# A change to a kernel

A Trainium2 kernel in raw Bass. Each change is traced through the code before it is run; then its result is given, and at the end why.

## The inputs

From the reference program:

~~~python
kernel_name = 'mk_flamingo_gated_d2_seqx_r8_5a8bd6'
~~~

The reference program's inputs, by name, type and shape:

~~~text
x: float32 [2, 512, 128]
ctx_512: float32 [2, 77, 64]
g_xattn: float32 [2]
g_ffn: float32 [2]
L0_xattn_Wq: float32 [128, 1024]
L0_xattn_Wk: float32 [64, 1024]
L0_xattn_Wv: float32 [64, 1024]
L0_xattn_Wo: float32 [1024, 128]
L0_xattn_bo: float32 [128]
L0_ffn_w_gate: float32 [512, 128]
L0_ffn_w_up: float32 [512, 128]
L0_ffn_w_down: float32 [128, 512]
L1_xattn_ln1_g: float32 [128]
L1_xattn_ln1_b: float32 [128]
L1_xattn_ln2_g: float32 [128]
L1_xattn_ln2_b: float32 [128]
L1_xattn_a1_wq: float32 [16, 128, 32]
L1_xattn_a1_wk: float32 [16, 128, 32]
L1_xattn_a1_wv: float32 [16, 128, 32]
L1_xattn_a1_li1_w: float32 [512, 128]
L1_xattn_a1_li1_b: float32 [128]
L1_xattn_a1_lnx_g: float32 [128]
L1_xattn_a1_lnx_b: float32 [128]
L1_xattn_a1_lny_g: float32 [128]
L1_xattn_a1_lny_b: float32 [128]
L1_xattn_a1_ln3_g: float32 [128]
L1_xattn_a1_ln3_b: float32 [128]
L1_xattn_a1_li2_w: float32 [128, 512]
L1_xattn_a1_li2_b: float32 [512]
L1_xattn_a1_li3_w: float32 [512, 128]
L1_xattn_a1_li3_b: float32 [128]
L1_xattn_a2_wq: float32 [16, 128, 32]
L1_xattn_a2_wk: float32 [16, 64, 32]
L1_xattn_a2_wv: float32 [16, 64, 32]
L1_xattn_a2_li1_w: float32 [512, 128]
L1_xattn_a2_li1_b: float32 [128]
L1_xattn_a2_lnx_g: float32 [128]
L1_xattn_a2_lnx_b: float32 [128]
L1_xattn_a2_lny_g: float32 [64]
L1_xattn_a2_lny_b: float32 [64]
L1_xattn_a2_ln3_g: float32 [128]
L1_xattn_a2_ln3_b: float32 [128]
L1_xattn_a2_li2_w: float32 [128, 512]
L1_xattn_a2_li2_b: float32 [512]
L1_xattn_a2_li3_w: float32 [512, 128]
L1_xattn_a2_li3_b: float32 [128]
L1_ffn_Wr: float32 [8, 128]
L1_ffn_W1: float32 [8, 128, 512]
L1_ffn_b1: float32 [8, 512]
L1_ffn_W2: float32 [8, 512, 128]
L1_ffn_b2: float32 [8, 128]
~~~

## The kernel

This version passes the check below. Parts that the changes do not touch are left out, as marked.

~~~python
from contextlib import ExitStack
import numpy as np
import concourse.bass as bass
import concourse.mybir as mybir
from concourse.alu_op_type import AluOpType as ALU
F32 = mybir.dt.float32
F32R = mybir.dt.float32r
BF16 = mybir.dt.bfloat16
ACT = mybir.ActivationFunctionType
AX = mybir.AxisListType
P = 128
NB = 2
NT = 4
TOK = NT * P
M = 77
CD = 64
H = 16
HS = 80
NCH = H * HS // P
HID = 512
NF = HID // P
D0 = 64
D1 = 32
HG = P // D1
NG = H // HG
NSTEP = NG * NB
EARLY = 2
EPS = 1e-5
MAGIC = 1.5 * 2.0 ** 23
PT_SLOTS = 6
ROWS = ["bo", "ln1_g", "ln1_b", "a1_li1_b", "a1_li3_b", "ln2_g", "ln2_b", "a2_li1_b", "a2_li3_b", "b2"]
COLS = ["a1_lnx_g", "a1_lnx_b", "a1_lny_g", "a1_lny_b", "a1_ln3_g", "a1_ln3_b", "a1_li2_b",
        "a2_lnx_g", "a2_lnx_b", "a2_lny_g", "a2_lny_b", "a2_ln3_g", "a2_ln3_b", "a2_li2_b", "f1_b1"]
COL_WIDTH = {c: NF if c in ("a1_li2_b", "a2_li2_b", "f1_b1") else 1 for c in COLS}
COL_AT = {c: sum(COL_WIDTH[x] for x in COLS[:n]) for n, c in enumerate(COLS)}
NCOL = sum(COL_WIDTH.values())
NROW = len(ROWS) * P + 4
LN_ORDER = [("x", 0), ("x", 1), ("f0", 0), ("f0", 1), ("ln1", 0), ("a1", 0), ("ln1", 1), ("a1", 1),
            ("a1f", 0), ("a1f", 1), ("ln2", 0), ("a2", 0), ("ln2", 1), ("a2", 1), ("a2f", 0), ("a2f", 1),
            ("f1", 0), ("f1", 1)]
LN_TRANSPOSED = [(site, b) for site, b in LN_ORDER if site not in ("f0", "ln1", "ln2")]
FFNS = ["a1f", "a2f", "f1"]
CROSS = ["l0", "a2"]
def build(nc, x, ctx_in, w64, w128, wf0, wa1, wa2, wa2kv, wf1, rows, cols, out):
    with ExitStack() as st:
        def sb(name, shape, dt=F32):
            return st.enter_context(nc.sbuf_tensor(name, shape, dt))
        def sem(name):
            return st.enter_context(nc.semaphore(name))
        r = sb("r", [P, NB, NT, P])
        xn = sb("xn", [P, NB, NT, P])
# ... lines 52 to 65 left out
        FK = at["FK"].rearrange("p (b n) -> p b n", b=NB)
        FV = at["FV"].rearrange("p (b n) -> p b n", b=NB)
        VO = at["VO"].rearrange("p (b k c) -> p b k c", b=NB, k=NCH)
# ... lines 69 to 74 left out
        PT = arena[:, 0:PT_SLOTS * NT * TOK].rearrange("p (s j n) -> p s j n", s=PT_SLOTS, j=NT)
# ... lines 76 to 79 left out
        V = early[:, :].rearrange("p (t n) -> p t n", t=NB * NT)
# ... lines 81 to 85 left out
        hid = sb("hid", [P, NB, NF, TOK])
        h_in, sg = hid[:, 0, :, :], hid[:, 1, 0:2, :]
        hqb = hid[:, 1, 2:3, :].rearrange("p a n -> p (a n)").bitcast(BF16).rearrange("p (s n) -> p s n", s=2)
        hqT = hid[:, 1, 3:4, :].rearrange("p a n -> p (a n)").bitcast(BF16).rearrange("p (s n) -> p s n", s=2)
# ... lines 90 to 116 left out
        cstats, cmv, cvar, crstd = (sb("cstats", [M, NB, 6]), sb("cmv", [M, NB, 2]),
                                    sb("cvar", [M, NB]), sb("crstd", [M, NB]))
        tg = sb("tg", [P, 4])
        wsum, wmean, winv = sb("wsum", [P, 3]), sb("wmean", [P, 3]), sb("winv", [P, 3])
        amx, ainv = sb("amx", [P, NB, NT]), sb("ainv", [P, NB, NT])
        dg, du, dout = sb("dg", [P, NB, NT]), sb("du", [P, NB, NT]), sb("dout", [P, NB, NT])
        hmx, hinv = sb("hmx", [P, NB, NT]), sb("hinv", [P, NB, NT])
        nmx, den, rden = sb("nmx", [P, 4, 8]), sb("den", [P, 4, 8]), sb("rden", [P, 4, 8])
        nm1, den1 = sb("nm1", [P, 8, NT]), sb("den1", [P, 8, NT])
        rd1 = sb("rd1", [P, HG, NT])
        rdx = xn[:, 0, :, :].rearrange("p t (h d) -> p t h d", d=D1)
        RT = xn[:, 1, :, :].rearrange("p t n -> p (t n)")
        lg, le = sb("lg", [P, NB, NT, 8]), sb("le", [P, NB, NT, 8])
        lmx, lsum, pg = sb("lmx", [P, NB, NT]), sb("lsum", [P, NB, NT]), sb("pg", [P, NB, NT])
        ps = st.enter_context(nc.psum_tensor("ps", [P, 8, TOK], F32))
        BANKS = {"S0": 0, "S1": 1, "S2": 2, "S3": 3, "T0": 4, "T1": 5, "A": 6, "B": 7}
        def bank(res):
            return ps[:, BANKS[res], :]
        def pair(u):
            return ps[:, 2 * u:2 * u + 2, :]
        def bank16(res):
            return bank(res).bitcast(BF16)
# ... lines 139 to 144 left out
        act_step = sem("act_step")
        dve_step = sem("dve_step")
        var_ready, rstd_ready = sem("var_ready"), sem("rstd_ready")
        cvar_ready, crstd_ready = sem("cvar_ready"), sem("crstd_ready")
        xn_ready = sem("xn_ready")
        xnT_ready, ynT_ready = sem("xnT_ready"), sem("ynT_ready")
        gates_ready = sem("gates_ready")
        ctxT_ready, ctxn_ready = sem("ctxT_ready"), sem("ctxn_ready")
        proj_ready = sem("proj_ready")
        fold_dve, fold_act = sem("fold_dve"), sem("fold_act")
        vo_dve, vo_act = sem("vo_dve"), sem("vo_act")
        diag_zero, pads_zero = [sem("diag_zero_k"), sem("diag_zero_v")], sem("pads_zero")
        nmax_ready, exp_done, pn_ready = sem("nmax_ready"), sem("exp_done"), sem("pn_ready")
        ptc_act, ptc_dve, pvc_done = sem("ptc_act"), sem("ptc_dve"), sem("pvc_done")
        wsum_ready, ws_ready, wq_ready = sem("wsum_ready"), sem("ws_ready"), sem("wq_ready")
        xq_ready, xqT_ready = sem("xq_ready"), sem("xqT_ready")
        dg_ready, silu_ready = sem("dg_ready"), sem("silu_ready")
        xscale_ready, xround_ready, xclip_ready = sem("xscale_ready"), sem("xround_ready"), sem("xclip_ready")
        hscale_ready, hround_ready, hclip_ready = sem("hscale_ready"), sem("hround_ready"), sem("hclip_ready")
        hq_ready, hqT_ready = sem("hq_ready"), sem("hqT_ready")
        f0_done = sem("f0_done")
        hi_ready = sem("hi_ready")
        lo_ready = sem("lo_ready")
        stack_q, stack_k = [sem(f"stack_q{j}") for j in range(HG)], [sem(f"stack_k{j}") for j in range(HG)]
        first_stack = [sem(f"first_stack{j}") for j in range(EARLY)]
        V_act, V_dve = sem("V_act"), sem("V_dve")
        nm1_ready, exp1_done, masked = sem("nm1_ready"), sem("exp1_done"), sem("masked")
        pt_act, pt_dve, pv1_done = sem("pt_act"), sem("pt_dve"), sem("pv1_done")
        rdx_ready, RT_ready, OT_ready = sem("rdx_ready"), sem("RT_ready"), sem("OT_ready")
        gelu_done = sem("gelu_done")
        logits_ready, lexp_done = sem("logits_ready"), sem("lexp_done")
        out_ready, stored = sem("out_ready"), sem("stored")
        block = st.enter_context(nc.Block())
        fulls, frees = {k: 0 for k in BANKS}, {k: 0 for k in BANKS}
        last = {}
        where, filled_when, read_when = {}, {}, {}
        def claim(pe, res, key, read_by=None, filled_by=None):
            if res in last:
                pe.wait_ge(*last[res])
            if read_by is None:
                frees[res] += 1
                read_by = (bank_free[res], frees[res])
            if filled_by is None:
                fulls[res] += 1
                filled_by = (bank_full[res], fulls[res])
            where[key], filled_when[key], read_when[key], last[res] = res, filled_by, read_by, read_by
        def filled(ins, key):
            return ins.then_inc(filled_when[key][0], 1)
        def await_bank(eng, key):
            eng.wait_ge(*filled_when[key])
            return where[key]
        def release(ins, key):
            return ins.then_inc(read_when[key][0], 1)
        def nth(site, b):
            return LN_ORDER.index((site, b)) + 1
        def nthT(site, b):
            return LN_TRANSPOSED.index((site, b)) + 1
        def col(name, k=0, n=P):
            return cols_sb[0:n, COL_AT[name] + k:COL_AT[name] + k + 1]
        def row(name):
            n = ROWS.index(name) * P
            return rows_sb[:, n:n + P]
        def row4(name):
            return row(name).unsqueeze(1).to_broadcast([P, NT, P])
        def out_bank(site, b):
            return "AB"[(b + (site == "li1")) % 2]
        FOLD = {
# ... lines 212 to 220 left out
        def proj_groups(site):
            n = FOLD[site]["n"]
            return [range(k, min(k + 3, n)) for k in range(0, n, 3)]
        def fold_uses(site):
            f = FOLD[site]
            if f["per"] * NB * M <= TOK:
                return [(k, range(NB)) for k in range(f["n"])]
            return [(k, range(b, b + 1)) for k in range(f["n"]) for b in range(NB)]
        def diag_view(site, kv):
            return diag[kv].rearrange("p (k h b m) -> p k h b m", h=FOLD[site]["per"], b=NB, m=M)
        def folded(site, kv, k, bs, b, src):
            per = FOLD[site]["per"]
            src = src[:, 0:per * len(bs) * M].rearrange("p (h b m) -> p h b m", b=len(bs), m=M)
            dst = (FK, FV)[kv][:, b, :].rearrange("p (h s) -> p h s", s=HS)
            return dst[:, k * per:(k + 1) * per, 0:M], src[:, :, b - bs[0], :]
        VO_GROUPS = [range(k, min(k + 4, NCH)) for k in range(0, NCH, 4)]
# ... lines 237 to 249 left out
        def await_copies(eng, copies, site, part):
            for copier in ("dve", "act"):
                done = [c[1:] for k, c in copies.items() if k[:2] == (site, part) and c[0] == copier]
                if done:
                    eng.wait_ge(*done[-1])
        def proj_before(site, kv):
            first = kv == 0 if site == "l0" else kv == 1
            return sum(2 * n_proj[s] for s in CROSS[:CROSS.index(site)]) + (0 if first else n_proj[site])
        FFN_W = {
# ... lines 259 to 262 left out
        NU = NB * NT * 2
        def unit(i):
            return i // 8, i // 2 % 4, i % 2
        PIECES = [[(0, 0), (0, 1), (0, 2), (0, 3)], [(1, 1), (1, 2), (1, 3)], [(2, 2), (3, 2), (2, 3), (3, 3)]]
        LATE_VALUES = [0, 1, 6, 8]
        NHB = NB * H
        def projection(m):
            return "qk"[m % 2], m // 2 % NB, m // 4
        def next_projection(n):
            g, e = n // (NB * HG) + 1, n % (NB * HG) - 2
            return 4 * g + e if g < NG and 0 <= e < 4 else None
        def part(name, g):
            return first_halves[name] if g == 0 else halves[name]
        def halves_free(eng, m):
            if m // 4 >= 2:
                for stacked in stack_q if projection(m)[0] == "q" else stack_k:
                    eng.wait_ge(stacked, 16 * 4 * (m // 4))
        def head(n):
            k = n // HG
            return k, k % NB, k // NB, n % HG
        @block.tensor
        def _(pe):
            def transposes(key, res, src, n, width=P, parts=P):
                for t in range(n):
                    m = pe.transpose(bank(res)[0:width, t * parts:(t + 1) * parts], src(t), ident[0:parts, 0:parts])
                filled(m, key)
            def ln_transposes(site, b):
                res = "AB"[b]
                claim(pe, res, ("ln", site, b), read_by=(ynT_ready, b + 1) if site == "a1" else
                      (xnT_ready, nthT(site, b)))
                pe.wait_ge(xn_ready, nth(site, b))
                transposes(("ln", site, b), res, lambda t: xn[:, b, t, :], NT)
            def ctx_transposes(name, src):
                claim(pe, "T0", name, read_by=(ctxT_ready, 1 + (name == "ctxnT")))
                for b in range(NB):
                    m = pe.transpose(bank("T0")[0:CD, b * M:(b + 1) * M], src[:, b, :], ident[0:M, 0:M])
                filled(m, name)
            def project_context(site, kv):
                w = FOLD[site]["wv" if kv else "wk"]
                src = ctxT if site == "l0" else ctxnT
                for n, ks in enumerate(proj_groups(site)):
                    res = f"{'S' if site == 'l0' else 'T'}{n % 2}"
                    claim(pe, res, ("proj", site, kv, n), read_by=(proj_ready, proj_before(site, kv) + n + 1))
                    if n == 0:
                        pe.wait_ge(loaded["wa2kv" if site == "a2" else "wv" if kv else "wk"], 16)
                    for i, k in enumerate(ks):
                        m = pe.matmul(bank(res)[:, i * NB * M:(i + 1) * NB * M], w[:, k * P:(k + 1) * P],
                                      src[:, :], start=True, stop=True)
                    filled(m, ("proj", site, kv, n))
            def fold(site, kv):
                src = diag_view(site, kv)
                wx = FOLD[site]["wo" if kv else "wq"]
                for n, (k, bs) in enumerate(fold_uses(site)):
                    pe.wait_ge(proj_ready, proj_before(site, kv) + k // 3 + 1)
                    res = ("T0", "T1", "A")[n % 3]
                    claim(pe, res, ("fold", site, kv, n),
                          read_by=fold_copies[site, kv, n][1:])
                    filled(pe.matmul(bank(res)[:, 0:H // FOLD[site]["n"] * len(bs) * M], wx(k),
                                     src[:, k, :, bs[0]:bs[-1] + 1, :], start=True, stop=True),
                           ("fold", site, kv, n))
            def transpose_values(site):
                await_copies(pe, fold_copies, site, 1)
                pe.wait_ge(pads_zero, 6 * (CROSS.index(site) + 1))
                for n, ks in enumerate(VO_GROUPS):
                    for b in range(NB):
                        res = f"T{b}"
                        claim(pe, res, ("vo", site, b, n),
                              read_by=vo_copies[site, b, n][1:])
                        transposes(("vo", site, b, n), res,
                                   lambda i: FV[:, b, (ks[0] + i) * P:(ks[0] + i + 1) * P], len(ks))
            def cross(site):
# ... lines 334 to 337 left out
                for i in range(NU + 3):
# ... lines 339 to 356 left out
                    if 2 <= i < NU + 2:
                        j = i - 2
                        for res, chunks in (("T1", (0, 1, 2)), ("T0", (3, 4))):
                            claim(pe, res, ("pt", site, j, res),
                                  read_by=(ptc_act if res == "T0" else ptc_dve, s * NU + j + 1))
                            if res == "T1":
                                pe.wait_ge(pn_ready, s * NU + j + 1)
                            transposes(("pt", site, j, res), res,
                                       lambda q: Pc[:, j % 2, (chunks[0] + q) * P:(chunks[0] + q + 1) * P],
                                       len(chunks))
                    if i >= 3:
                        j = i - 3
                        b, t, half = unit(j)
                        pe.wait_ge(ptc_act, s * NU + j + 1)
                        pe.wait_ge(ptc_dve, s * NU + j + 1)
                        res = out_bank(site, b)
                        if j % (NU // NB) == 0:
# ... lines 374 to 403 left out
            def ffn_down(site, b):
                w2 = FFN_W[site][1]
                pe.wait_ge(gelu_done, FFNS.index(site) * NB + b + 1)
                res = out_bank(site, b)
                claim(pe, res, ("out", site, b))
                for t in range(NT):
                    for k in range(NF):
                        m = pe.matmul(bank(res)[:, t * P:(t + 1) * P], hid[:, b, k, t * P:(t + 1) * P],
                                      w2[:, k * P:(k + 1) * P], start=(k == 0), stop=(k == NF - 1))
                filled(m, ("out", site, b))
# ... lines 414 to 425 left out
            def gate_up(n):
                b, t = n // NT, n % NT
                if t == 0:
                    pe.wait_ge(xqT_ready, b + 1)
                for q in range(2):
                    res = f"S{2 * (n % 2) + q}"
                    claim(pe, res, ("gu", n, q), read_by=None if q else (silu_ready, n + 1))
                    filled(pe.matmul(bank(res), xqT[:, b, t * P:(t + 1) * P], wf0b[:, q, :], start=True, stop=True),
                           ("gu", n, q))
            def xq_transposes(b):
                pe.wait_ge(xq_ready, b + 1)
                claim(pe, "T0", ("xq", b), read_by=(xqT_ready, b + 1))
                for t in range(NT):
                    m = pe.transpose(bank16("T0")[:, t * P:(t + 1) * P], xqb[:, b, t * P:(t + 1) * P], identb[:, :])
                filled(m, ("xq", b))
# ... lines 441 to 468 left out
            def project(m):
                which, b, g = projection(m)
                if which == "q":
                    pe.wait_ge(xnT_ready, nthT("a1", b))
                else:
                    pe.wait_ge(ynT_ready, b + 1)
                w, src = (wa1_sb[:, 0, :], xnT) if which == "q" else (wa1_sb[:, 1, :], ynT)
                res = ("S0", "S2", "A", "B")[m] if m < 4 else "B"
                claim(pe, res, ("qk", m), read_by=(lo_ready, m + 1))
                filled(pe.matmul(bank(res), w[:, g * P:(g + 1) * P], src[:, b, :], start=True, stop=True), ("qk", m))
            def scores(n, u):
                k, b, g, j = head(n)
                if u == 0:
                    if n < EARLY:
                        pe.wait_ge(first_stack[n], 16 * 8)
                    elif n % (NB * HG) < HG or HG <= n < HG + EARLY:
                        pe.wait_ge(stack_q[n % HG], 16 * 4 * (n // (NB * HG) + 1))
                        pe.wait_ge(stack_k[n % HG], 16 * 4 * (n // (NB * HG) + 1))
                for i in range(2 * u, 2 * u + 2):
                    claim(pe, f"S{i}", ("s1", n, i), read_by=(exp1_done, NT * n + i + 1))
                    filled(pe.matmul(bank(f"S{i}"), Qs[:, j, b, i * P:(i + 1) * P], Ks[:, j, b, :],
                                     start=True, stop=True), ("s1", n, i))
            turn = [0]
            def next_T():
                turn[0] += 1
                return f"T{turn[0] % 2}"
            def p_transposes(n, piece):
                res = next_T()
                blocks = PIECES[piece]
                pe.wait_ge(masked, NT * n + max(i for i, _ in blocks) + 1)
                claim(pe, res, ("p1", n, piece),
                      read_by=((pt_act, n + 1), (pt_dve, 2 * n + 1), (pt_dve, 2 * n + 2))[piece])
                transposes(("p1", n, piece), res,
                           lambda q: pring[:, n % 2, blocks[q][0], blocks[q][1] * P:(blocks[q][1] + 1) * P],
                           len(blocks))
# ... lines 504 to 522 left out
            def sums_transposes(k):
                pe.wait_ge(rdx_ready, k + 1)
                res = next_T()
                claim(pe, res, ("rt", k), read_by=(RT_ready, k + 1))
                transposes(("rt", k), res, lambda t: rdx[:, t, :, :].rearrange("p h d -> p (h d)"), NT)
            def project_values(t, res):
                pe.wait_ge(ynT_ready, t // NT + 1)
                claim(pe, res, ("v", t), read_by=((V_act, V_dve)[t % 2], t // 2 + 1))
                filled(pe.matmul(bank(res), ynT[:, t // NT, t % NT * P:(t % NT + 1) * P], wa1_sb[:, 2, :],
                                 start=True, stop=True), ("v", t))
# ... lines 533 to 539 left out
            def li1(b):
                pe.wait_ge(OT_ready, NSTEP - 1 + b)
                res = out_bank("li1", b)
                claim(pe, res, ("out", "li1", b))
                for t in range(NT):
                    for g in range(NG):
                        m = pe.matmul(bank(res)[:, t * P:(t + 1) * P], hid[:, b, g, t * P:(t + 1) * P],
                                      wa1_sb[:, 3, g * P:(g + 1) * P], start=(g == 0), stop=(g == NG - 1))
                filled(m, ("out", "li1", b))
# ... lines 549 to 616 left out
            def stack_up(name, g, j, b0, b1, done):
                stack, halves_of = {"q": (Qs, "hhll"), "k": (Ks, "hlhl")}[name]
                for c in range(4):
                    src = part(name + halves_of[c], g)
                    sp.dma_start(stack[c * D1:(c + 1) * D1, j, b0:b1, :].bitcast(F32),
                                 src[j * D1:(j + 1) * D1, b0:b1, :].bitcast(F32)).then_inc(done, 16)
# ... lines 623 to 647 left out
            def zero_diag(kv):
                pool.memset(diag[kv], 0.0).then_inc(diag_zero[kv], 1)
            def zero_pads(site):
                for f in (FK, FV):
                    for b in range(NB):
                        pads = f[:, b, :].rearrange("p (h s) -> p h s", s=HS)[:, :, M:HS]
                        pool.memset(pads, 0.0).then_inc(pads_zero, 1)
                await_bank(pool, ("fold", site, 0, n_fold[site] - 1))
                for s in range(2):
                    pads = Pc[:, s, :].rearrange("p (h s) -> p h s", s=HS)[:, :, M:HS]
                    pool.memset(pads, 0.0).then_inc(pads_zero, 1)
            def power(*sites, batches=range(NB)):
                for site, b in LN_ORDER:
                    if site in sites and b in batches:
                        pool.wait_ge(var_ready, nth(site, b))
                        pool.tensor_tensor(rstd[:, b, :], var[:, b, :], minus_half[:, :], ALU.pow)\
                            .then_inc(rstd_ready, 1)
# ... lines 665 to 688 left out
        def _(act):
            steps = [0]
            def settle(ins):
                steps[0] += 1
                ins.then_inc(act_step, 1)
                act.wait_ge(act_step, steps[0])
            preloads = [0]
            def preload(function):
                act.wait_ge(pool_consts, 5)
                act.activation(unread[:, preloads[0]:preloads[0] + 1], minus_half[:, 0:1], function)
                preloads[0] += 1
            def ln_evac(site, b, names=None, dst=None, last=True):
                key = ("ln", site, b)
                res = await_bank(act, key)
                dst = xnT if dst is None else dst
                if names:
                    ins = act.activation(dst[:, b, :], bank(res), ACT.Identity, bias=col(names[1]),
# ... lines 706 to 725 left out
            def fold(site, kv):
                f = FOLD[site]
                for n, (k, bs) in enumerate(fold_uses(site)):
                    if fold_copies[site, kv, n][0] == "act":
                        key = ("fold", site, kv, n)
                        res = await_bank(act, key)
                        for b in bs:
                            dst, src = folded(site, kv, k, bs, b, bank(res))
                            ins = act.activation(dst, src, ACT.Copy, scale=f["scale"] if kv == 0 else 1.0)
                        release(ins, key)
            def transpose_values(site):
                for n, ks in enumerate(VO_GROUPS):
                    for b in range(NB):
                        if vo_copies[site, b, n][0] == "act":
                            key = ("vo", site, b, n)
                            res = await_bank(act, key)
                            release(act.activation(VO[:, b, ks[0]:ks[-1] + 1, :].rearrange("p k n -> p (k n)"),
                                                   bank(res)[:, 0:len(ks) * P], ACT.Copy), key)
            def round_x(b):
                act.wait_ge(xscale_ready, b + 1)
                for t in range(NT):
                    ins = act.activation(xn[:, b, t, :], xn[:, b, t, :], ACT.Copy, bias=MAGIC,
                                         scale=ainv[:, b, t:t + 1])
                ins.then_inc(xround_ready, 1)
            def x_to_bf16(b):
                act.wait_ge(xclip_ready, b + 1)
                act.activation(xqb[:, b, :].rearrange("p (t n) -> p t n", t=NT), xn[:, b, :, :], ACT.Copy,
                               bias=-MAGIC).then_inc(xq_ready, 1)
            def xq_evac(b):
                await_bank(act, ("xq", b))
                release(act.activation(xqT[:, b, :], bank16("T0")[:, 0:TOK], ACT.Copy), ("xq", b))
            def cross(site):
                s = CROSS.index(site)
                act.wait_ge(pads_zero, 6 * (s + 1))
                for i in range(NU + 2):
                    if i >= 2:
                        j = i - 2
                        if s * NU + j >= 4:
                            act.wait_ge(pvc_done, s * NU + j - 3)
                        key = ("pt", site, j, "T0")
                        await_bank(act, key)
                        ins = act.activation(PTc[:, j % 4, 3:5, :].rearrange("p k n -> p (k n)"),
                                             bank("T0")[:, 0:2 * P], ACT.Copy)
                        release(ins, key)
                    if i < NU:
                        act.wait_ge(nmax_ready, s * NU + i + 1)
                        for h in range(8):
                            key = ("sc", site, i, h // 4)
# ... lines 774 to 779 left out
                    if site == "l0" and i == 1:
# ... lines 781 to 783 left out
                        release(act.activation(ctxnT[:, :], bank("T0")[0:CD, 0:NB * M], ACT.Identity,
                                               bias=col("a2_lny_b", n=CD), scale=col("a2_lny_g", n=CD)),
                                "ctxnT")
                    if site == "l0" and i == NU:
                        round_x(0)
                    if site == "a2" and i == 3:
                        ln_evac("a2", 1, ("a2_lnx_g", "a2_lnx_b"))
                    if site == "a2" and i == NU:
                        ln_evac("a2f", 0, ("a2_ln3_g", "a2_ln3_b"))
            def gelu(site, b, names=None):
                for k in range(NF):
                    if k == 2 and b == 0:
                        ln_evac(site, 1, names)
                    key = ("up", site, b, k)
                    res = await_bank(act, key)
                    release(act.activation(hid[:, b, k, :], bank(res), ACT.Gelu, bias=col(FFN_W[site][2], k)), key)
# ... lines 800 to 806 left out
            act.wait_ge(loaded["rows"], 16)
            act.activation(tg[:, :], rows_sb[:, len(ROWS) * P:NROW], ACT.Tanh).then_inc(gates_ready, 1)
            cross("l0")
            def silu(n):
                b, t = n // NT, n % NT
                act.wait_ge(dg_ready, b + 1)
                res = await_bank(act, ("gu", n, 0))
                if n >= 2:
                    act.wait_ge(*read_when["gu", n - 2, 1])
                release(act.activation(sg[:, n % 2, :], bank(res), ACT.Silu, scale=dg[:, b, t:t + 1]),
                        ("gu", n, 0))
            x_to_bf16(0)
            preload(ACT.Silu)
            xq_evac(0)
            silu(0)
            silu(1)
            for n in range(NB * NT + 2):
                if 1 <= n < NB * NT - 1:
                    silu(n + 1)
                if 1 <= n <= NB * NT:
                    j = n - 1
                    act.wait_ge(hscale_ready, j + 1)
                    act.activation(h_in[:, j % 4, :], h_in[:, j % 4, :], ACT.Copy, bias=MAGIC,
                                   scale=hinv[:, j // NT, j % NT:j % NT + 1]).then_inc(hround_ready, 1)
                if n >= 2:
                    j = n - 2
                    act.wait_ge(hclip_ready, j + 1)
                    if j >= 2:
                        await_bank(act, ("hq", j - 2))
                    act.activation(hqb[:, j % 2, :], h_in[:, j % 4, :], ACT.Copy, bias=-MAGIC).then_inc(hq_ready, 1)
                if n == 0:
                    round_x(1)
                if n == 1:
                    x_to_bf16(1)
                    xq_evac(1)
            def high_half(m):
                which, b, g = projection(m)
                halves_free(act, m)
                res = await_bank(act, ("qk", m))
                act.activation(part(which + "h", g)[:, b, :], bank(res), ACT.Copy,
                               scale=float(D1) ** -0.5 if which == "q" else 1.0).then_inc(hi_ready, 1)
            def sums_across(k):
                res = await_bank(act, ("rt", k))
                release(act.activation(RT[:, :], bank(res), ACT.Copy), ("rt", k))
            def copy_values(t):
                key = ("v", t)
                res = await_bank(act, key)
                release(act.activation(V[:, t, :], bank(res), ACT.Copy), key)
# ... lines 855 to 895 left out
            cross("a2")
            for site, names in (("a2f", ("a2_ln3_g", "a2_ln3_b")), ("f1", None)):
                if site == "a2f":
                    preload(ACT.Gelu)
# ... lines 900 to 908 left out
        def _(dve):
            steps = [0]
            def did(ins):
                steps[0] += 1
                ins.then_inc(dve_step, 1)
                return ins
            freed = []
            def read_out(ins, key):
                freed.append(read_when[key])
                release(ins, key)
            def settle():
                dve.wait_ge(dve_step, steps[0])
                while freed:
                    dve.wait_ge(*freed.pop(0))
            def ln_stats(site, b, src):
                for t in range(NT):
                    did(dve.bn_stats(stats[:, b, t, :], src[:, b, t, :]))
                settle()
                for t in range(NT):
                    did(dve.bn_aggr(mv[:, b, t, :], stats[:, b, t, :]))
                settle()
                scale, offset = (1.0 + EPS, EPS * EPS) if site == "ln1" else (1.0, EPS)
                dve.tensor_scalar(var[:, b, :], mv[:, b, :, 1], scale, offset, ALU.mult, ALU.add)\
                    .then_inc(var_ready, 1)
            def ln_norm(site, b, src, affine=None, dst=None):
                dve.wait_ge(rstd_ready, nth(site, b))
                if affine is None:
                    for t in range(NT):
                        ins = dve.tensor_scalar(xn[:, b, t, :], src[:, b, t, :], mv[:, b, t, 0:1],
                                                rstd[:, b, t:t + 1], ALU.subtract, ALU.mult)
                else:
                    for t in range(NT):
                        did(dve.scalar_tensor_tensor(dst[:, b, t, :], src[:, b, t, :], mv[:, b, t, 0:1],
                                                     row(affine[0]), ALU.subtract, ALU.mult))
                    settle()
                    for t in range(NT):
                        ins = dve.scalar_tensor_tensor(dst[:, b, t, :], dst[:, b, t, :], rstd[:, b, t:t + 1],
                                                       row(affine[1]), ALU.mult, ALU.add)
                ins.then_inc(xn_ready, 1)
                dve.wait_ge(xn_ready, nth(site, b))
            def ln(site, src, affine=None, dst=None):
                for b in range(NB):
                    ln_stats(site, b, src)
                for b in range(NB):
                    ln_norm(site, b, src, affine, dst)
            def fold(site, kv):
                f = FOLD[site]
                for n, (k, bs) in enumerate(fold_uses(site)):
                    if fold_copies[site, kv, n][0] == "dve":
                        key = ("fold", site, kv, n)
                        res = await_bank(dve, key)
                        for b in bs:
                            dst, src = folded(site, kv, k, bs, b, bank(res))
                            ins = dve.tensor_scalar(dst, src, f["scale"] if kv == 0 else 1.0, None, ALU.mult)
                        release(ins, key)
            def transpose_values(site):
                for n, ks in enumerate(VO_GROUPS):
                    for b in range(NB):
                        if vo_copies[site, b, n][0] == "dve":
                            key = ("vo", site, b, n)
                            res = await_bank(dve, key)
                            release(dve.tensor_copy(VO[:, b, ks[0]:ks[-1] + 1, :].rearrange("p k n -> p (k n)"),
                                                    bank(res)[:, 0:len(ks) * P]), key)
            def mean_weights():
                await_bank(dve, "wsum")
                read_out(dve.tensor_scalar(wmean[:, :], bank("B")[:, 0:3], 1.0 / (P * HID), 1e-5, ALU.mult, ALU.max),
                         "wsum")
                settle()
                did(dve.reciprocal(winv[:, :], wmean[:, :]))
                settle()
            def ternary(q):
                tmp = wq_f[:, q % 2, :]
                did(dve.tensor_scalar(tmp, wf0_sb[:, q, :], winv[:, q:q + 1], MAGIC, ALU.mult, ALU.add))
                settle()
                did(dve.tensor_scalar(tmp, tmp, MAGIC + 1.0, MAGIC - 1.0, ALU.min, ALU.max))
                settle()
                dve.tensor_scalar(wf0b[:, q, :], tmp, MAGIC, None, ALU.subtract).then_inc(wq_ready, 1)
            def cross(site):
                s = CROSS.index(site)
                for i in range(NU + 2):
                    j = i - 2
                    if j >= 0:
                        dve.wait_ge(exp_done, s * NU + j + 1)
                        did(dve.reciprocal(rden[:, j % 4, :], den[:, j % 4, :]))
                        settle()
                        pv = Pc[:, j % 2, :].rearrange("p (h s) -> p h s", s=HS)[:, :, 0:M]
                        dve.tensor_tensor(pv, pv, rden[:, j % 4, :].unsqueeze(2).to_broadcast([P, 8, M]),
                                          ALU.mult).then_inc(pn_ready, 1)
                    if i < NU:
                        for q in range(2):
                            await_bank(dve, ("sc", site, i, q))
                        src = pair(i % 2)[:, :, 0:4 * HS].rearrange("p q (h s) -> p q h s", s=HS)[:, :, :, 0:M]
                        dve.tensor_reduce(nmx[:, i % 4, :].rearrange("p (q h) -> p q h", q=2), src, AX.X, ALU.max,
                                          negate=True).then_inc(nmax_ready, 1)
                    if j >= 0:
                        if s * NU + j >= 4:
                            dve.wait_ge(pvc_done, s * NU + j - 3)
                        key = ("pt", site, j, "T1")
                        await_bank(dve, key)
                        ins = dve.tensor_copy(PTc[:, j % 4, 0:3, :].rearrange("p k n -> p (k n)"),
                                              bank("T1")[:, 0:3 * P])
                        release(ins, key)
                    if site == "a2" and i == 12:
                        add_to_xb(0, "a2")
                    if site == "a2" and i == 13:
                        ln_stats("a2f", 0, xo)
                    if site == "a2" and i == 14:
                        ln_norm("a2f", 0, xo)
                    if site == "l0" and i == 12:
                        l0_out(0)
                    if site == "l0" and i == 13:
                        ln_stats("f0", 0, r)
                    if site == "l0" and i == 14:
                        ln_norm("f0", 0, r)
                    if site == "l0" and i == 15:
                        scale_x(0)
                    if site == "l0" and i == NU + 1:
                        clip_x(0)
                    if site == "a2" and i == 0:
                        ln_norm("ln2", 1, xo, ("ln2_g", "ln2_b"), x1)
                    if site == "a2" and i == 1:
                        ln_stats("a2", 1, x1)
                    if site == "a2" and i == 2:
                        ln_norm("a2", 1, x1)
                    if site == "a2" and i in (4, 5):
                        did(dve.tensor_tensor(xb[:, i - 4, :, :], x1[:, i - 4, :, :], row4("a2_li1_b"), ALU.add))
                    if site == "l0" and i == 1:
                        fold("l0", 1)
                        transpose_values("l0")
                        dve.wait_ge(loaded["wf0"], 16)
                        dve.tensor_reduce(wsum[:, :], wf0_sb, AX.X, ALU.add,
                                          apply_absolute_value=True).then_inc(wsum_ready, 1)
                    if site == "l0" and i == 4:
# ... lines 1042 to 1044 left out
                    if site == "l0" and i in (9, 11):
                        b = (i - 9) // 2
                        dve.wait_ge(loaded["rows"], 16)
                        dve.wait_ge(gates_ready, 1)
                        did(dve.scalar_tensor_tensor(r[:, b, :, :], row4("bo"), tg[:, 0:1], r[:, b, :, :],
                                                     ALU.mult, ALU.add))
            def out4(site, b):
                key = ("out", site, b)
                return bank(await_bank(dve, key)).rearrange("p (t n) -> p t n", t=NT), key
            def add_to_xb(b, out_of):
                src, key = out4(out_of, b)
                read_out(dve.tensor_tensor(xo[:, b, :, :], src, xb[:, b, :, :], ALU.add), key)
                settle()
            def ln_both(site, before, src):
                before(0)
                ln_stats(site, 0, src)
                before(1)
                ln_norm(site, 0, src)
                ln_stats(site, 1, src)
                ln_norm(site, 1, src)
            def bias_and_residual(name):
                for b in range(NB):
                    did(dve.tensor_tensor(xb[:, b, :, :], x1[:, b, :, :], row4(name), ALU.add))
                settle()
                for b in range(NB):
                    did(dve.tensor_tensor(xb[:, b, :, :], xb[:, b, :, :], xo[:, b, :, :], ALU.add))
                settle()
            def l0_out(b):
                settle()
                src, key = out4("l0", b)
                read_out(dve.scalar_tensor_tensor(r[:, b, :, :], src, tg[:, 0:1], r[:, b, :, :],
                                                  ALU.mult, ALU.add), key)
                settle()
            def scale_x(b):
                did(dve.tensor_reduce(amx[:, b, :], xn[:, b, :, :], AX.X, ALU.max, apply_absolute_value=True))
                settle()
                did(dve.tensor_scalar(amx[:, b, :], amx[:, b, :], 1e-5, None, ALU.max))
                settle()
                did(dve.reciprocal(ainv[:, b, :], amx[:, b, :]))
                dve.tensor_scalar(dg[:, b, :], amx[:, b, :], wmean[:, 0:1], 1.0 / 127.0, ALU.mult, ALU.mult)\
                    .then_inc(dg_ready, 1)
                did(dve.tensor_scalar(du[:, b, :], amx[:, b, :], wmean[:, 1:2], 1.0 / 127.0, ALU.mult, ALU.mult))
                settle()
                dve.tensor_scalar(ainv[:, b, :], ainv[:, b, :], 127.0, None, ALU.mult).then_inc(xscale_ready, 1)
            def clip_x(b):
                dve.wait_ge(xround_ready, b + 1)
                dve.tensor_scalar(xn[:, b, :, :], xn[:, b, :, :], MAGIC + 127.0, MAGIC - 128.0, ALU.min, ALU.max)\
                    .then_inc(xclip_ready, 1)
            def f0_out(b):
                did(dve.tensor_scalar(dout[:, b, :], hmx[:, b, :], wmean[:, 2:3], 1.0 / 127.0, ALU.mult, ALU.mult))
                settle()
                did(dve.tensor_scalar(dout[:, b, :], dout[:, b, :], tg[:, 2:3], None, ALU.mult))
                settle()
                src, key = out4("f0", b)
                for t in range(NT):
                    ins = dve.scalar_tensor_tensor(r[:, b, t, :], src[:, t, :], dout[:, b, t:t + 1],
                                                   r[:, b, t, :], ALU.mult, ALU.add)
                read_out(ins, key)
                settle()
            dve.wait_ge(loaded["ctx"], 16)
            for b in range(NB):
                did(dve.bn_stats(cstats[:, b, :], ctx_sb[:, b, :]))
            settle()
            for b in range(NB):
                did(dve.bn_aggr(cmv[:, b, :], cstats[:, b, :]))
            settle()
            dve.tensor_scalar(cvar[:, :], cmv[:, :, 1], EPS, None, ALU.add).then_inc(cvar_ready, 1)
            dve.wait_ge(loaded["x"], 16)
            ln("x", r)
            dve.wait_ge(crstd_ready, 1)
            for b in range(NB):
                ins = dve.tensor_scalar(ctxn[:, b, :], ctx_sb[:, b, :], cmv[:, b, 0:1], crstd[:, b:b + 1],
                                        ALU.subtract, ALU.mult)
            ins.then_inc(ctxn_ready, 1)
            fold("l0", 0)
            cross("l0")
            l0_out(1)
            ln_stats("f0", 1, r)
            for n in range(NB * NT + 3):
                if n < NB * NT:
                    b, t = n // NT, n % NT
                    res = await_bank(dve, ("gu", n, 1))
                    dve.wait_ge(silu_ready, n + 1)
                    if n >= 4:
                        dve.wait_ge(hq_ready, n - 3)
                    read_out(dve.scalar_tensor_tensor(h_in[:, n % 4, :], bank(res), du[:, b, t:t + 1],
                                                      sg[:, n % 2, :], ALU.mult, ALU.mult), ("gu", n, 1))
                if 1 <= n <= NB * NT:
                    bj, tj = (n - 1) // NT, (n - 1) % NT
                    if n == 1:
                        settle()
                    did(dve.tensor_scalar(hmx[:, bj, tj:tj + 1], hmx[:, bj, tj:tj + 1], 1e-5, None, ALU.max))
                settle()
                if n < NB * NT:
                    did(dve.tensor_reduce(hmx[:, b, t:t + 1], h_in[:, n % 4, :], AX.X, ALU.max,
                                          apply_absolute_value=True))
                if 1 <= n <= NB * NT:
                    did(dve.reciprocal(hinv[:, bj, tj:tj + 1], hmx[:, bj, tj:tj + 1]))
                    settle()
                    dve.tensor_scalar(hinv[:, bj, tj:tj + 1], hinv[:, bj, tj:tj + 1], 127.0, None, ALU.mult)\
                        .then_inc(hscale_ready, 1)
                if 2 <= n < NB * NT + 2:
                    j = n - 2
                    dve.wait_ge(hround_ready, j + 1)
                    dve.tensor_scalar(h_in[:, j % 4, :], h_in[:, j % 4, :], MAGIC + 127.0, MAGIC - 128.0,
                                      ALU.min, ALU.max).then_inc(hclip_ready, 1)
                if n >= 3:
                    j = n - 3
                    if j >= 2:
                        dve.wait_ge(f0_done, j - 1)
                    res = await_bank(dve, ("hq", j))
                    release(dve.tensor_copy(hqT[:, j % 2, :], bank16(res)[:, 0:HID]), ("hq", j))
                if n == 0:
                    ln_norm("f0", 1, r)
                    scale_x(1)
                if n == 1:
                    clip_x(1)
                if n == NB * NT:
                    f0_out(0)
                if n == NB * NT + 1:
                    ln_stats("ln1", 0, r)
                if n == NB * NT + 2:
                    ln_norm("ln1", 0, r, ("ln1_g", "ln1_b"), x1)
            def low_half(m):
                which, b, g = projection(m)
                scale = float(D1) ** -0.5 if which == "q" else 1.0
                dve.wait_ge(hi_ready, m + 1)
                halves_free(dve, m)
                res = await_bank(dve, ("qk", m))
                ins = dve.scalar_tensor_tensor(part(which + "l", g)[:, b, :], bank(res), scale,
                                               part(which + "h", g)[:, b, :].bitcast(F32), ALU.mult, ALU.subtract)
                release(ins, ("qk", m))
            def copy_values(t):
                key = ("v", t)
                res = await_bank(dve, key)
                release(dve.tensor_copy(V[:, t, :], bank(res)), key)
# ... lines 1181 to 1193 left out
            def pt_copy(n, piece):
                key = ("p1", n, piece)
                res = await_bank(dve, key)
                if n >= PT_SLOTS:
                    dve.wait_ge(pv1_done, (n - PT_SLOTS) // HG + 1)
                slot = n % PT_SLOTS
                if piece == 1:
                    dst, src = PT[:, slot, 1:NT, P:2 * P], bank(res)[:, 0:3 * P].rearrange("p (j n) -> p j n", j=3)
                else:
                    dst, src = PT[:, slot, 2:4, 2 * P:4 * P], bank(res).rearrange("p (j n) -> p j n", j=2)
                release(dve.tensor_copy(dst, src), key)
            def inverse_sums(k):
                dve.wait_ge(exp1_done, NT * HG * (k + 1))
                j0 = HG * k % 8
                did(dve.reciprocal(rd1[:, :, :], den1[:, j0:j0 + HG, :]))
                settle()
                dve.tensor_copy(rdx[:, :, :, :], rd1[:, :, :].rearrange("p h t -> p t h").unsqueeze(3)
                                .to_broadcast([P, NT, HG, D1])).then_inc(rdx_ready, 1)
            def normalise(k):
                b, g = k % NB, k // NB
                dve.wait_ge(RT_ready, k + 1)
                if k == 0:
                    for stacked in stack_q + stack_k:
                        dve.wait_ge(stacked, 16 * 4)
                await_bank(dve, ("o1", k))
                release(dve.tensor_tensor(hid[:, b, g, :], bank("A"), RT[:, :], ALU.mult),
                        ("o1", k))
            for n in range(NHB + 4):
                for u in range(2):
                    if n < NHB:
                        for i in range(2 * u, 2 * u + 2):
                            await_bank(dve, ("s1", n, i))
                        dve.tensor_reduce(nm1[:, n % 8, 2 * u:2 * u + 2], pair(u), AX.X, ALU.max,
                                          negate=True).then_inc(nm1_ready, 1)
                    if u == 1 and next_projection(n):
# ... lines 1229 to 1268 left out
            def a2_out(b):
                src, key = out4("a2f", b)
                read_out(dve.scalar_tensor_tensor(r[:, b, :, :], src, tg[:, 1:2], r[:, b, :, :], ALU.mult, ALU.add),
                         key)
                settle()
# ... lines 1274 to 1302 left out
def kernel(**inp):
# ... lines 1304 to 1306 left out
    E = 7
    def chunks(w):
        return w.reshape(-1, P, w.shape[1]).transpose(1, 0, 2)
    def heads(w):
        return w.transpose(1, 0, 2).reshape(w.shape[1], -1)
    def tall(v):
        v = v if v.size % P == 0 else np.concatenate([v, np.zeros(P - v.size, v.dtype)])
        return v.reshape(-1, P).T
# ... lines 1315 to 1340 left out
    for name, v in data.items():
        arrays["in_" + name] = np.ascontiguousarray(v)
        args[name] = nc.dram_tensor("in_" + name, v.shape, mybir.dt.from_np(v.dtype), kind="ExternalInput").ap()
    args["out"] = nc.dram_tensor("out_0", (P, NB, NT, P), F32, kind="ExternalOutput").ap()
# ... lines 1345 to 1348 left out
~~~

## The check

Each version is built for the chip and then run in the instruction-level simulator with its race detector on. The run must end, and the outputs must be finite and agree with the reference within bounds. A version can fail by a data race, a semaphore race, a deadlock, NaN or inf, wrong values, a read of memory that it has not written, or a refusal by the build. The simulator fills memory that was never written with NaN and refuses most reads of bytes that still belong to an earlier tile. The race detector takes semaphore waits and drains, with what follows from them, as order. Queue order serves between TensorE's matmuls and transposes, except in the row-tile case below; on another engine it does not order a compute instruction's write after an earlier compute instruction's read, whatever the distance. It also counts as data races, when nothing orders them, two engines on one PSUM bank and 32-partition quadrant, reads included; two matmuls from different row tiles of one tiling mode into one bank and quadrant; and two Pool instructions in which different Q7 cores both read or both write the same 16 partitions, the cores being counted from each operand's start partition. A wait on an engine's compute instruction covers its earlier compute instructions. Most reads of SBUF or PSUM bytes last written under another tensor's name are refused, padding included.

## Change 1, to the kernel above

~~~diff
--- before.py
+++ after.py
@@ -159,8 +159,8 @@
         wsum_ready, ws_ready, wq_ready = sem("wsum_ready"), sem("ws_ready"), sem("wq_ready")
         xq_ready, xqT_ready = sem("xq_ready"), sem("xqT_ready")
         dg_ready, silu_ready = sem("dg_ready"), sem("silu_ready")
-        xscale_ready, xround_ready, xclip_ready = sem("xscale_ready"), sem("xround_ready"), sem("xclip_ready")
-        hscale_ready, hround_ready, hclip_ready = sem("hscale_ready"), sem("hround_ready"), sem("hclip_ready")
+        xscale_ready, xround_ready = sem("xscale_ready"), sem("xround_ready")
+        hscale_ready, hround_ready = sem("hscale_ready"), sem("hround_ready")
         hq_ready, hqT_ready = sem("hq_ready"), sem("hqT_ready")
         f0_done = sem("f0_done")
         hi_ready = sem("hi_ready")
@@ -748,7 +748,7 @@
                                          scale=ainv[:, b, t:t + 1])
                 ins.then_inc(xround_ready, 1)
             def x_to_bf16(b):
-                act.wait_ge(xclip_ready, b + 1)
+                act.wait_ge(xround_ready, b + 1)
                 act.activation(xqb[:, b, :].rearrange("p (t n) -> p t n", t=NT), xn[:, b, :, :], ACT.Copy,
                                bias=-MAGIC).then_inc(xq_ready, 1)
             def xq_evac(b):
@@ -830,7 +830,7 @@
                                    scale=hinv[:, j // NT, j % NT:j % NT + 1]).then_inc(hround_ready, 1)
                 if n >= 2:
                     j = n - 2
-                    act.wait_ge(hclip_ready, j + 1)
+                    act.wait_ge(hround_ready, j + 1)
                     if j >= 2:
                         await_bank(act, ("hq", j - 2))
                     act.activation(hqb[:, j % 2, :], h_in[:, j % 4, :], ACT.Copy, bias=-MAGIC).then_inc(hq_ready, 1)
@@ -1022,8 +1022,6 @@
                         ln_norm("f0", 0, r)
                     if site == "l0" and i == 15:
                         scale_x(0)
-                    if site == "l0" and i == NU + 1:
-                        clip_x(0)
                     if site == "a2" and i == 0:
                         ln_norm("ln2", 1, xo, ("ln2_g", "ln2_b"), x1)
                     if site == "a2" and i == 1:
@@ -1078,22 +1076,13 @@
             def scale_x(b):
                 did(dve.tensor_reduce(amx[:, b, :], xn[:, b, :, :], AX.X, ALU.max, apply_absolute_value=True))
                 settle()
-                did(dve.tensor_scalar(amx[:, b, :], amx[:, b, :], 1e-5, None, ALU.max))
-                settle()
-                did(dve.reciprocal(ainv[:, b, :], amx[:, b, :]))
-                dve.tensor_scalar(dg[:, b, :], amx[:, b, :], wmean[:, 0:1], 1.0 / 127.0, ALU.mult, ALU.mult)\
-                    .then_inc(dg_ready, 1)
-                did(dve.tensor_scalar(du[:, b, :], amx[:, b, :], wmean[:, 1:2], 1.0 / 127.0, ALU.mult, ALU.mult))
-                settle()
-                dve.tensor_scalar(ainv[:, b, :], ainv[:, b, :], 127.0, None, ALU.mult).then_inc(xscale_ready, 1)
-            def clip_x(b):
-                dve.wait_ge(xround_ready, b + 1)
-                dve.tensor_scalar(xn[:, b, :, :], xn[:, b, :, :], MAGIC + 127.0, MAGIC - 128.0, ALU.min, ALU.max)\
-                    .then_inc(xclip_ready, 1)
+                did(dve.tensor_scalar(amx[:, b, :], amx[:, b, :], 1e-5, 1.0 / 127.0, ALU.max, ALU.mult))
+                settle()
+                dve.reciprocal(ainv[:, b, :], amx[:, b, :]).then_inc(xscale_ready, 1)
+                dve.tensor_scalar(dg[:, b, :], amx[:, b, :], wmean[:, 0:1], None, ALU.mult).then_inc(dg_ready, 1)
+                did(dve.tensor_scalar(du[:, b, :], amx[:, b, :], wmean[:, 1:2], None, ALU.mult))
             def f0_out(b):
-                did(dve.tensor_scalar(dout[:, b, :], hmx[:, b, :], wmean[:, 2:3], 1.0 / 127.0, ALU.mult, ALU.mult))
-                settle()
-                did(dve.tensor_scalar(dout[:, b, :], dout[:, b, :], tg[:, 2:3], None, ALU.mult))
+                did(dve.tensor_scalar(dout[:, b, :], hmx[:, b, :], wmean[:, 2:3], tg[:, 2:3], ALU.mult, ALU.mult))
                 settle()
                 src, key = out4("f0", b)
                 for t in range(NT):
@@ -1133,21 +1122,14 @@
                     bj, tj = (n - 1) // NT, (n - 1) % NT
                     if n == 1:
                         settle()
-                    did(dve.tensor_scalar(hmx[:, bj, tj:tj + 1], hmx[:, bj, tj:tj + 1], 1e-5, None, ALU.max))
+                    did(dve.tensor_scalar(hmx[:, bj, tj:tj + 1], hmx[:, bj, tj:tj + 1], 1e-5, 1.0 / 127.0,
+                                          ALU.max, ALU.mult))
                 settle()
                 if n < NB * NT:
                     did(dve.tensor_reduce(hmx[:, b, t:t + 1], h_in[:, n % 4, :], AX.X, ALU.max,
                                           apply_absolute_value=True))
                 if 1 <= n <= NB * NT:
-                    did(dve.reciprocal(hinv[:, bj, tj:tj + 1], hmx[:, bj, tj:tj + 1]))
-                    settle()
-                    dve.tensor_scalar(hinv[:, bj, tj:tj + 1], hinv[:, bj, tj:tj + 1], 127.0, None, ALU.mult)\
-                        .then_inc(hscale_ready, 1)
-                if 2 <= n < NB * NT + 2:
-                    j = n - 2
-                    dve.wait_ge(hround_ready, j + 1)
-                    dve.tensor_scalar(h_in[:, j % 4, :], h_in[:, j % 4, :], MAGIC + 127.0, MAGIC - 128.0,
-                                      ALU.min, ALU.max).then_inc(hclip_ready, 1)
+                    dve.reciprocal(hinv[:, bj, tj:tj + 1], hmx[:, bj, tj:tj + 1]).then_inc(hscale_ready, 1)
                 if n >= 3:
                     j = n - 3
                     if j >= 2:
@@ -1157,8 +1139,6 @@
                 if n == 0:
                     ln_norm("f0", 1, r)
                     scale_x(1)
-                if n == 1:
-                    clip_x(1)
                 if n == NB * NT:
                     f0_out(0)
                 if n == NB * NT + 1:
~~~

### Trace

**Step 1, the hunks in order.**
- Semaphores `xclip_ready` and `hclip_ready` are dropped.
- `x_to_bf16(b)` waits `xround_ready` instead of `xclip_ready`. It touches `xn` and `xqb`.
- The ACT loop's conversion waits `hround_ready, j + 1` instead of `hclip_ready`. It touches `h_in` and `hqb`.
- The call of `clip_x(0)` in DVE `cross` goes.
- `scale_x` folds 1/127 into `amx`. `xscale_ready` moves to the reciprocal, `dg` and `du` lose a factor, the settle after `du` goes and `clip_x` goes.
- `f0_out` merges two multiplies into one with two pointer scalars.
- In the DVE loop, `hmx` gets 1/127. The reciprocal itself increments `hscale_ready`, and the `settle()` between it and the removed multiply goes. The DVE clip goes.
- The call of `clip_x(1)` goes.

**Step 2, counts.** Do any waits remain on the dropped semaphores? The printed `clip_x` and the DVE clip held the increments, and the two ACT waits were renamed. `round_x` still increments `xround_ready` once per b, and the ACT loop increments `hround_ready` once per j. ACT at n=2 waits `hround_ready` ≥ 1, which was incremented at n=1 (j=0). At n=9, j=7 needs 8, and the round of j=8-1=7 was issued in trip n=8. No wait lacks its increment.

**Step 3, values.** After the change `amx` holds max/127, and `ainv` = 127/max. `dg` = `amx`·`wmean[0]` is the old product, and `du` likewise. `dout` = `hmx`·`wmean[2]`·`tg[2]` is also the old product. Could the missing clip matter? |x|·(127/max) exceeds 127 by rounding error only, and adding `MAGIC` rounds it to 127, so neither bound of the clip would bite. The values agree.

**Step 4, operand legality.** `f0_out` takes two `[P,1]` scalars, both F32. The Trainium skill's Vector engine page asks only that two such scalars share a dtype. Both are in SBUF and start at partition 0. `ALU.max, ALU.mult` with two immediates is the same form as the old clip with its two operations. Legal.

**Step 5, `x_to_bf16` on ACT.** ACT writes `xn[:, b]` in four activations, and the last increments `xround_ready`. ACT then waits for b+1 before reading. The wait covers the four. `round_x` overwrites `xn` that the DVE reduce read; between them come the DVE settle after the reduce and then `xscale_ready`. Ordered.

**Step 6, later DVE writers of `xn`.** With `clip_x` gone, does something still order ACT's read in `x_to_bf16(1)` before DVE rewrites `xn`? ACT issues it in trip n=1, and `hq_ready`'s first increment comes from trip n=2. DVE waits `hq_ready` ≥ 1 at n=4, and a wait on ACT's instruction covers its earlier ones. `ln1` at n=10 writes `x1`, and `xn` is written only later. This closes on `dve.wait_ge(hq_ready, n - 3)`.

**Step 7, `du` without its settle.** For b=0, `scale_x(0)` runs at i=15. At i=16, j=14, `did(dve.reciprocal(rden...))` followed by `settle()` waits for all counted steps, `du` among them. The first read is at n=0. For b=1, `scale_x(1)` runs at n=0 and the read is at n=4; the `settle()` of n=1 lies between. Both are ordered.

**Step 8, `h_in`.** The multiply writes `h_in[:, n % 4, :]`. The `settle()` after it waits the freed bank semaphore, so the reduce is ordered. ACT's round of slot j needs `hscale_ready` j+1, incremented at trip j+1 after a `settle()` that covers reduce j. The rewrite at n+4 waits `hq_ready`. Ordered.

**Step 9, `hmx` across trips.** The removed `settle()` stood after the reduce in the same trip. Did it serve only `hinv`? Trip n=1 now runs: multiply into slot 1; `settle()` from `if n == 1:`; scale of `hmx[0,0]`; `settle()`; reduce writing `hmx[0,1]`; reciprocal of `hmx[0,0]`. Nothing else happens in that trip: `n >= 3` is false, and `clip_x(1)` is gone.

Trip n=2 runs: `await_bank(dve, ("gu", 2, 1))`, wait `silu_ready` ≥ 3, multiply into slot 2. The `if n == 1:` settle does not fire. Then
`did(dve.tensor_scalar(hmx[:, bj, tj:tj + 1], hmx[:, bj, tj:tj + 1], 1e-5, 1.0 / 127.0,`
reads and overwrites `hmx[0,1]`, which the reduce of trip n=1 wrote. The trip's plain `settle()` stands after this instruction. In the earlier code the reduce was covered by the settle before the multiply by 127.

**Step 10, could another wait cover it?** `silu_ready` 3 comes from `silu(2)`, which ACT issues at the top of its trip n=1, before its wait on `hscale_ready` 1. So it follows from nothing after DVE's reduce of n=1. `silu(2)` itself waits the release of `("gu", 0, 1)`, from DVE trip 0. The bank `("gu", 2, 1)` is S1, filled by TensorE after that same release of trip 0. Neither reaches the reduce.

Middle trip n=5, for `hmx[1,0]` from reduce n=4: `silu_ready` 6 is `silu(5)`, issued in ACT trip 4 after `hscale_ready` 3 only. The reciprocal after reduce 4 gives `hscale_ready` 4. `hq_ready` ≥ 2 belongs to j=1. In trip 4, after the reduce, the wait on `("hq", 1)` depends on `hscale_ready` 2. None covers it.

Last trip n=8, element `hmx[1,3]`: there is no multiply at all, so only the reciprocal and the `hqT` copy of trip 7 stand between, with waits for `hq` j=4 and `f0_done`. Again nothing covers it.

**Step 11, does queue order serve?** One to three DVE instructions lie between. The Trainium skill's Vector engine page says its drain does not make a same-engine read-after-write safe, and that one intervening op removed the measured staleness. That bears on silicon values; the race check counts semaphore waits and drains as order, with queue order granted to TensorE. The pair is a write followed by a read and a write of the same four bytes per partition, with no wait.

**Step 12, the rest.** `f0_out(0)` at n=8 follows the trip's `settle()`, so its `hmx[:, 0, :]` is complete. The reciprocal writes each `hinv` column once, and ACT reads it after `hscale_ready`. The omitted part of `cross` does not decide any of this.

**Step 13, weighing.** Values, counts and operands hold. One fault stands: the `hmx` reduce and the next trip's in-place scale have lost their settle, from n=2 on, on every schedule. Simulated values may well come out right, but the detector should report the pair. The forecast is a data race on `hmx`.

Verdict before the run: it fails with a data race (chance of passing: 8 in 100).

### Result

The version failed with a data race.

~~~text
RaceCondition: Single-core race (core 0)
READ(hmx) without proper synchronization with prior op WRITE(hmx) which is DVE instruction #181, but this READ is only synchronized with DVE instructions through #180.
Prior Instruction I-4299 : DVE TensorReduce wait:S[dve_step]>=69 out=[dt.float32@hmx_set+1:[[8, 128], [1, 1]]] in=[dt.float32@hid_set+512:[[4096, 128], [1, 512]]] op=AluOpType.max axis=AxisListType.X apply_absolute_value=True  update:S[dve_step]++1
Current Instruction I-4304 : DVE TensorScalarPtr out=[dt.float32@hmx_set+1:[[8, 128], [1, 1]]] in=[dt.float32@hmx_set+1:[[8, 128], [1, 1]], 0.00001, 0.007874015748031496] op0=AluOpType.max reverse0=False op1=AluOpType.mult reverse1=False apply_transpose=False is_tensor_scalar_addr=False is_scalar_tensor_tensor=False is_tensor_tensor_scan=False negate_second_output=False  update:S[dve_step]++1
~~~

## Trying a fix

Step 9 of the trace found this fault. In the message, `hmx_set+1` is `hmx[0,1]`: I-4299, DVE instruction #181, is the reduce of trip n=1, and I-4304 is the scale of trip n=2, synchronized only through #180. A repair must settle before every scale, since later trips repeat the pair.

~~~diff
--- before.py
+++ after.py
@@ -1121,6 +1121,5 @@
                 if 1 <= n <= NB * NT:
                     bj, tj = (n - 1) // NT, (n - 1) % NT
-                    if n == 1:
-                        settle()
+                    settle()
                     did(dve.tensor_scalar(hmx[:, bj, tj:tj + 1], hmx[:, bj, tj:tj + 1], 1e-5, 1.0 / 127.0,
                                           ALU.max, ALU.mult))
~~~

The settle now runs in each trip from 1 to 8, before the in-place scale, so `dve_step` covers the reduce of the trip before, the last one included. It waits only for increments of instructions already issued, the multiply's freed bank among them, so it adds no cycle and changes no count. The reciprocal still follows the trip's second settle. What is left is a fault hidden behind this one, or rounding that moved with the folded 1/127; both look unlikely. Chance of passing: 90 in 100.

The patched version passed the check.

The run confirms the cure, though the patched version was not run on a chip. It adds a little order: in trips 2 to 7 the scale also waits for the multiply's bank release through `freed`. "A repair must settle before every scale" is too strong: trip 1 already had its `settle()`, and a bare wait on `dve_step` would cover the reduce. No part of the change is taken back.

## Why change 1 failed

The deciding rule is the check's: between two compute instructions of one engine, semaphore waits and drains, with what follows from them, give order, while queue order serves only between TensorE's matmuls and transposes, except in the row-tile case. In the kernel before the change, the `settle()` after `did(dve.reciprocal(hinv...` covered the trip's reduce into `hmx` as well as the reciprocal. Trip 0 has no such reciprocal: its reduce is covered by the wait on `xn_ready` that ends `ln_norm("f0", 1, r)` and by the first `settle()` in `scale_x(1)`, and again by the `settle()` under `if n == 1:`.

On a chip, the Trainium skill's VectorE page says one intervening DVE op removed the stale reads it measured. Here at least two stand between, so harm is unlikely but not ruled out (not run).

The trace in hindsight. Step 9 decided it.

One detail is true but too weak (step 10), and one is false (step 11). Step 10: the wait on `("hq", 1)` "depends on `hscale_ready` 2". ACT issues that conversion in its trip 3 after waiting `hscale_ready` 3, which DVE's trip 3 gives, so reduce 4 is still uncovered. Step 11: "One to three DVE instructions lie between". From trip 2 on there are two (reciprocal and multiply, or in trip 8 reciprocal and `hqT` copy) or three, never one.

The patched version keeps the dropped clips, the 1/127 folding and the unsettled `du`, which bears out steps 3 and 7 in the simulator. The message settles step 11's question of queue order.

To carry over. When an instruction is merged away together with the `settle()` before it, list every earlier read and write which that wait covered, and check that some other wait still orders each before the next access that conflicts with it, including accesses in the next loop trip.
